# A change to a kernel

A Trainium2 kernel in raw Bass. Each change is traced through the code before it is run; then its result is given, and at the end why.

## The inputs

From the reference program:

~~~python
kernel_name = 'mk_xattn_seq_d1_seqx_r2_aae670'
_drawn_inputs = setup_inputs
def setup_inputs(seed: int=0):
    np.random.seed(seed)
    _w = jnp.asarray
    def _rec_inputs():
        import jax
        import jax.numpy as jnp
        _rk = jax.random.key(seed)
        x = -0.000125 + 0.9999 * jax.random.normal(jax.random.fold_in(_rk, 1), (8, 100, 1024), jnp.float32)
        _lenS = 100 - jax.random.randint(jax.random.fold_in(_rk, 7), (8,), 0, max(1, 100 // 4) + 1, jnp.int32)
        _lenS2 = 722 - jax.random.randint(jax.random.fold_in(_rk, 8), (8,), 0, max(1, 722 // 4) + 1, jnp.int32)
        _ctx_1024P = jax.random.normal(jax.random.fold_in(_rk, 11), (8, 16, 512), jnp.float32)
        _ctx_1024c = jax.random.dirichlet(jax.random.fold_in(_rk, 511), 0.3 * jnp.ones((16,), jnp.float32), (8, 722))
        _ctx_1024t = jnp.einsum('bsk,bkd->bsd', _ctx_1024c, _ctx_1024P)
        _ctx_1024t = _ctx_1024t * jax.lax.rsqrt(jnp.mean(jnp.square(_ctx_1024t)) + 1e-12) * 0.953939
        ctx_1024 = 4.13588e-05 + 0.999923 * (_ctx_1024t + 0.3 * jax.random.normal(jax.random.fold_in(_rk, 611), (8, 722, 512), jnp.float32))
        return (x, ctx_1024)
    x, ctx_1024 = _rec_inputs()
    def _L0_xattn_setup():
        import jax, jax.numpy as jnp
        import numpy as np
        EPS = 1e-06
        def _rmsnorm(x, w):
            var = jnp.mean(jnp.square(x), axis=-1, keepdims=True)
            return x * jax.lax.rsqrt(var + EPS) * w
        key = jax.random.key(seed)
        ks = jax.random.split(key, 6)
        B, N, M = (4, 2048, 1024)
        d_model, memory_dim = (1024, 512)
        hidden_states = jax.random.normal(ks[0], (B, N, d_model), dtype=jnp.float32)
        memory = jax.random.normal(ks[1], (B, M, memory_dim), dtype=jnp.float32)
        W_mem = jax.random.normal(ks[2], (d_model, memory_dim), dtype=jnp.float32) / np.sqrt(memory_dim)
        W_gate = jax.random.normal(ks[3], (d_model, 2 * d_model), dtype=jnp.float32) / np.sqrt(2 * d_model)
        b_gate = jax.random.normal(ks[4], (d_model,), dtype=jnp.float32) * 0.01
        norm_w = jnp.ones((d_model,), dtype=jnp.float32)
        return {'hidden_states': hidden_states, 'memory': memory, 'W_mem': W_mem, 'W_gate': W_gate, 'b_gate': b_gate, 'norm_w': norm_w}
    _L0_xattn_all = _L0_xattn_setup()
    _L0_xattn_in = {k: v for k, v in _L0_xattn_all.items() if k in ('W_mem', 'W_gate', 'b_gate', 'norm_w')}
    del _L0_xattn_all
    return {'x': x, 'ctx_1024': ctx_1024, 'L0_xattn_W_mem': _L0_xattn_in['W_mem'], 'L0_xattn_W_gate': _L0_xattn_in['W_gate'], 'L0_xattn_b_gate': _L0_xattn_in['b_gate'], 'L0_xattn_norm_w': _L0_xattn_in['norm_w']}
def setup_inputs(seed=0):
    import zlib
    import numpy as np
    out = dict(_drawn_inputs(seed))
    spreads = {'L0_xattn_norm_w': (1.0, 0.2)}
    factors = {'L0_xattn_b_gate': 50.344}
    for name, (base, spread) in spreads.items():
        noise = np.random.default_rng([zlib.crc32(name.encode()), seed]).standard_normal(out[name].shape)
        drawn = base * np.exp(spread * noise) if base else spread * noise
        out[name] = jnp.asarray(drawn.astype(out[name].dtype))
    for name, factor in factors.items():
        out[name] = (out[name] * factor).astype(out[name].dtype)
    return out
~~~

## The kernel

This version passes the check below. Parts that the changes do not touch are left out, as marked.

~~~python
from contextlib import ExitStack
import concourse.bass as bass
from concourse import mybir
B, N, D = 8, 100, 1024
M, C = 722, 512
P = 128
R = B * N
H = R // 2
KD, KC = D // P, C // P
MT = M // P
ML = M - MT * P
MH = M // 2
# ... lines 13 to 34 stand in the diff
    with top:
        def sb(scope, name, shape, dt=F32):
            return scope.enter_context(nc.sbuf_tensor(name, shape, dt))
        def sem(name):
            return top.enter_context(nc.semaphore(name))
        act_hi = sb(top, "act_hi", [P, KD, R], F32R)
        act_lo = sb(top, "act_lo", [P, KD, R], F32R)
        q_hi = sb(top, "q_hi", [P, KC, R], F32R)
        q_lo = sb(top, "q_lo", [P, KC, R], F32R)
        acc = sb(top, "acc", [P, KD, R])
        w_stage = sb(top, "w_stage", [P, 2, WB])
        w_hi = [sb(top, f"w_hi{i}", [P, WB], F32R) for i in range(2)]
        w_lo = [sb(top, f"w_lo{i}", [P, WB], F32R) for i in range(2)]
        ident = sb(top, "ident", [P, P])
        bias_t = sb(top, "bias_t", [P, KD])
        norm_t = sb(top, "norm_t", [P, KD])
        table_probe = sb(top, "table_probe", [P, 1])
# ... lines 52 to 69 left out
        mc = sb(top, "mc", [P, KD, R])
        x_again = sb(top, "x_again", [P, KD, R])
        gate = sb(top, "gate", [P, 2, BANK])
# ... lines 73 to 98 stand in the diff
        cn_in = [sem(f"cn_in{s}") for s in range(2)]
        const_in = sem("const_in")
        xa_in = sem("xa_in")
        stored = sem("stored")
        x_hi_done, x_lo_done = sem("x_hi_done"), sem("x_lo_done")
        w_hi_done, w_lo_done = sem("w_hi_done"), sem("w_lo_done")
        first_hi_done, first_lo_done = sem("first_hi_done"), sem("first_lo_done")
# ... lines 106 to 111 left out
        w_used = sem("w_used")
# ... lines 113 to 117 left out
        mc_made = sem("mc_made")
        gate_made = sem("gate_made")
        mean_made = sem("mean_made")
# ... lines 121 to 127 left out
        gx_saved = sem("gx_saved")
        mc_saved = sem("mc_saved")
        gate_summed = sem("gate_summed")
        gate_done = sem("gate_done")
        gated, fused = sem("gated"), sem("fused")
# ... lines 133 to 152 stand in the diff
            def load_x(k):
                sp.dma_start(acc[:, k, :], xT[k * P:(k + 1) * P, :]).then_inc(x_in[k], 16)
            def load_w(j, src, slot):
                if not isinstance(j, int) or j >= 2:
                    sp.wait_ge(w_lo_done, j - 1)
                sp.dma_start(w_stage[:, slot, :], src).then_inc(w_in[slot], 16)
# ... lines 159 to 165 left out
            def load_ctx(b, first=False):
# ... lines 167 to 170 left out
                if not first:
                    sp.wait_ge(cn_lo_done, 2 * b)
# ... lines 173 to 176 left out
            sp.dma_start(acc[:, 0, 0:H], xT[0:P, 0:H]).then_inc(x_first_in, 16)
            for i in range(2):
                cols = slice(i * C // 2, (i + 1) * C // 2)
# ... lines 180 to 186 stand in the diff
            load_x(4)
            load_x(5)
            load_w(2, w_mem[2], 0)
# ... lines 190 to 194 left out
            sp.dma_start(bias_t[:, :], b_gate).then_inc(const_in, 16)
# ... lines 196 to 211 left out
            load_w(J_MC + 3, w_mem_t[3], 1)
            load_w(J_G2, w_gate_mc[0], 0)
            sp.wait_ge(mc_made, 1)
# ... lines 215 to 232 stand in the diff
            def halves(hi, lo, k):
                return [(hi[:, k, h * H:(h + 1) * H], lo[:, k, h * H:(h + 1) * H]) for h in range(2)]
            pe.wait_ge(idle_work_set, 1)
            for _ in range(WARM_UP):
                nc.tensor.matmul(bank(7, P), idle_work[:, :], idle_work[:, :], start=True, stop=True)
# ... lines 238 to 253 stand in the diff
                    for c in range(KC):
                        done = three([bank(c, H), bank(c + 4, H)], w_tile(k // 2 % 2, k % 2 * 4 + c),
                                     halves(act_hi, act_lo, k), False, False)
                else:
                    for h in range(2):
                        for c in range(KC):
                            done = three([bank(c + 4 * h, H)], w_tile(k // 2 % 2, k % 2 * 4 + c),
                                         halves(act_hi, act_lo, k)[h:h + 1], False, True)
                            if (h, c) != (1, KC - 1):
# ... lines 263 to 277 stand in the diff
                    pe.wait_ge(w_lo_done, J_GX + 1 + b)
                    fill(0)
                pe.wait_ge(ct_lo_done, 2 * b + 2)
                pe.wait_ge(qb_copied, 2 * b + 2)
                for h in range(2):
                    at = h * (MH - 1)
                    for k in range(KC):
                        for lhs, rhs, part in ((qb_hi, ct_hi, 0), (qb_hi, ct_lo, 1), (qb_lo, ct_hi, 2)):
                            done = nc.tensor.matmul(bank(h, MH + 1, N), lhs[:, k, :],
# ... lines 287 to 302 left out
                for t in range(MT + 1):
                    if t in (0, 3):
                        pe.wait_ge(cn_lo_done, 2 * b + 1 + t // 3)
                    rows = P if t < MT else ML
                    for lhs, rhs, part in ((pt_hi, cn_hi, 0), (pt_hi, cn_lo, 1), (pt_lo, cn_hi, 2)):
                        done = nc.tensor.matmul(bank(PCB, C, N), lhs[0:rows, t, :], rhs[0:rows, t, :],
                                                start=t == 0 and part == 0, stop=t == MT and part == 2)
                done.then_inc(pc_made, 1)
                fill(3)
                pe.wait_ge(pc_scaled, b + 1)
                for c in range(KC):
                    done = nc.tensor.transpose(bank(PTB5, N, P, c * N), pc[:, c * P:(c + 1) * P],
                                               ident[0:N, 0:N])
                done.then_inc(pcT_made, 1)
            pe.wait_ge(consts_set, 1)
            pe.wait_ge(q_lo_done, KC)
# ... lines 319 to 327 stand in the diff
                    if free:
                        pe.wait_ge(mc_saved, 2 * q + u - 1)
                    for k in range(KC):
                        done = three([bank(2 * u, H), bank(2 * u + 1, H)], w_tile(slot, u * KC + k),
                                     halves(q_hi, q_lo, k), k == 0, k == KC - 1)
                    done.then_inc(mc_made, 1)
            pe.wait_ge(w_lo_done, J_MC + 1)
            for h in range(2):
                pe.wait_ge(at_lo_done, B // 2 if h == 0 else B)
                for k in range(KC):
                    done = three([bank(h, H)], w_tile(0, k), [halves(q_hi, q_lo, k)[h]], k == 0, k == KC - 1)
            done.then_inc(mc_made, 1)
            pe.wait_ge(gx_saved, 2 * B)
            mc_block(0, 0, False, first_tile=1)
            mc_block(1, 1, True)
# ... lines 343 to 398 stand in the diff
                act.wait_ge(w_in[slot], 8 * (j - slot) + 16)
                if free is not None:
                    act.wait_ge(*free)
                elif not isinstance(j, int) or j >= 2:
                    act.wait_ge(w_used, j - 1)
                home = slot if home is None else home
                nc.scalar.activation(w_hi[home][:, :], w_stage[:, slot, :], ACT.Copy).then_inc(w_hi_done, 1)
            def split_x(k):
                act.wait_ge(x_in[k], 16)
                nc.scalar.activation(act_hi[:, k, :], acc[:, k, :], ACT.Copy).then_inc(x_hi_done, 1)
# ... lines 409 to 415 left out
            def split_ctx(b, part):
# ... lines 417 to 421 left out
                else:
                    act.wait_ge(cn_in[1], 32 * b + 32)
                    nc.scalar.activation(cn_hi[:, 3:MT, :], cn_stage[:, 3:MT, :], ACT.Copy)
                    nc.scalar.activation(cn_hi[0:ML, MT, :], cn_stage[0:ML, MT, :],
                                         ACT.Copy).then_inc(cn_hi_done, 1)
            act.wait_ge(x_first_in, 16)
            nc.scalar.activation(act_hi[:, 0, 0:H], acc[:, 0, 0:H], ACT.Copy).then_inc(first_hi_done, 1)
            for i in range(2):
                cols = slice(i * C // 2, (i + 1) * C // 2)
                act.wait_ge(w_first_in[i], 16)
                nc.scalar.activation(w_hi[0][:, cols], w_stage[:, 0, cols], ACT.Copy).then_inc(first_hi_done, 1)
            act.wait_ge(x_in[0], 16)
# ... lines 434 to 440 stand in the diff
            split_x(4)
            split_w(2, 0)
            split_x(5)
# ... lines 444 to 465 left out
            def save_gate(b):
                nc.scalar.activation(acc[:, bass.ds(b, 1), 0:H].rearrange("p k r -> p (k r)"), bank(GXB, H),
                                     ACT.Copy).then_inc(gx_saved, 1)
            def step(b, slot, more):
                act.wait_ge(neg_top_set, b + 1)
                nc.scalar.activation(probs[:, :].rearrange("p (h m) -> p h m", h=2), scores, ACT.Exp,
                                     bias=neg_top[:, :], scale=float(D) ** -0.5,
                                     accum_out=row_sum[:, :]).then_inc(exp_done, 1)
                split_w(J_GX + 1 + b, 1 - slot)
                if not isinstance(b, int) or b > 0:
                    split_ctx(b, 1)
                if more:
                    copy_q(b + 1)
                act.wait_ge(probsT_made, b + 1)
                nc.scalar.activation(pt_hi[:, 0:MT, :], bank(PTB, MT * N).rearrange("p (t n) -> p t n", n=N),
                                     ACT.Copy)
                nc.scalar.activation(pt_hi[0:ML, MT, :], bank(PTB5, N, ML, KC * N), ACT.Copy).then_inc(pt_hi_done, 1)
                if more:
                    split_ctxT(b + 1)
                act.wait_ge(pc_made, b + 1)
                act.wait_ge(inv_set, b + 1)
                nc.scalar.activation(pc[:, :], bank(PCB, C, N), ACT.Copy,
                                     scale=row_inv[:, :]).then_inc(pc_scaled, 1)
                act.wait_ge(pcT_made, b + 1)
                if more:
                    save_gate(b)
                nc.scalar.activation(q_hi[:, :, bass.ds(b * N, N)],
                                     bank(PTB5, KC * N).rearrange("p (c n) -> p c n", n=N),
# ... lines 494 to 500 stand in the diff
            step(1, 1, True)
            with act.Fori(1, B // 2 - 1) as i:
                step(2 * i, 0, True)
# ... lines 504 to 509 left out
            def mc_tile(k, u):
                act.wait_ge(mc_made, k + 1)
                src = ps[:, 2 * u * BANK:(2 * u + 2) * BANK].rearrange("p (h m) -> p h m", h=2)[:, :, 0:H]
                nc.scalar.activation(act_hi[:, bass.ds(k, 1), :].rearrange("p k (h r) -> p (k h) r", h=2), src,
                                     ACT.Copy)
# ... lines 515 to 526 stand in the diff
                mc_tile(2 * q + 1, 1)
                if q < 2:
                    split_w(J_MC + 2 + q, q, (mc_made, 2 * q + 2))
# ... lines 530 to 572 stand in the diff
                return nc.vector.tensor_tensor(out, whole, hi.bitcast(F32), ALU.subtract)
            def split_w(j, slot, home=None):
                dve.wait_ge(w_hi_done, j + 1)
                home = slot if home is None else home
                minus(w_lo[home][:, :], w_stage[:, slot, :], w_hi[home][:, :]).then_inc(w_lo_done, 1)
            def split_x(k):
                dve.wait_ge(x_hi_done, k + 1)
                minus(act_lo[:, k, :], acc[:, k, :], act_hi[:, k, :]).then_inc(x_lo_done, 1)
# ... lines 581 to 585 left out
            def split_ctx(b, part):
# ... lines 587 to 589 left out
                else:
                    minus(cn_lo[:, 3:MT, :], cn_stage[:, 3:MT, :], cn_hi[:, 3:MT, :])
                    minus(cn_lo[0:ML, MT, :], cn_stage[0:ML, MT, :], cn_hi[0:ML, MT, :]).then_inc(cn_lo_done, 1)
            nc.vector.memset(idle_work[:, :], 0.0).then_inc(idle_work_set, 1)
            dve.wait_ge(first_hi_done, 1)
            minus(act_lo[:, 0, 0:H], acc[:, 0, 0:H], act_hi[:, 0, 0:H]).then_inc(first_lo_done, 1)
            for i in range(2):
                cols = slice(i * C // 2, (i + 1) * C // 2)
                dve.wait_ge(first_hi_done, i + 2)
                minus(w_lo[0][:, cols], w_stage[:, 0, cols], w_hi[0][:, cols]).then_inc(first_lo_done, 1)
            dve.wait_ge(x_hi_done, 1)
# ... lines 601 to 607 stand in the diff
            split_x(4)
            split_w(2, 0)
            split_x(5)
# ... lines 611 to 628 left out
            def save_gate(b):
                dve.wait_ge(w_used, J_GX + 1 + b)
                nc.vector.tensor_copy(acc[:, bass.ds(b, 1), H:R].rearrange("p k r -> p (k r)"),
                                      bank(GXB + 1, H)).then_inc(gx_saved, 1)
            def step(b, slot, more):
                for h in range(2):
                    dve.wait_ge(scores_made, 2 * b + h + 1)
                    nc.vector.reduce_max(top_score[:, h:h + 1], bank(h, MH + 1, N), AX.X).then_inc(top_found, 1)
                dve.wait_ge(top_found, 2 * b + 2)
                nc.vector.tensor_scalar(neg_top[:, :], top_score[:, 0:1], top_score[:, 1:2],
                                        -float(D) ** -0.5, ALU.max, ALU.mult).then_inc(neg_top_set, 1)
                if more:
                    copy_q(b + 1)
                split_w(J_GX + 1 + b, 1 - slot)
                dve.wait_ge(exp_done, b + 1)
                nc.vector.reciprocal(row_inv[:, :], row_sum[:, :]).then_inc(inv_set, 1)
                dve.wait_ge(pt_hi_done, b + 1)
                minus(pt_lo[:, 0:MT, :], bank(PTB, MT * N).rearrange("p (t n) -> p t n", n=N), pt_hi[:, 0:MT, :])
                minus(pt_lo[0:ML, MT, :], bank(PTB5, N, ML, KC * N), pt_hi[0:ML, MT, :]).then_inc(pt_lo_done, 1)
                if not isinstance(b, int) or b > 0:
                    split_ctx(b, 1)
                if more:
                    split_ctxT(b + 1)
                if more:
                    save_gate(b)
                dve.wait_ge(at_hi_done, b + 1)
# ... lines 655 to 661 stand in the diff
            step(1, 1, True)
            with dve.Fori(1, B // 2 - 1) as i:
                step(2 * i, 0, True)
# ... lines 665 to 668 left out
            dve.wait_ge(mc_made, 1)
            nc.vector.memset(mean_w[:, :], 1.0 / D).then_inc(mean_w_set, 1)
# ... lines 671 to 677 stand in the diff
                    .then_inc(mc_lo_done, 1)
            def split_gate_w(t):
                split_w(J_G2 + t, t % 2, W_HOME[t])
            for q in range(KD // 2):
                mc_tile(2 * q, 0)
                mc_tile(2 * q + 1, 1)
                if q < 2:
# ... lines 685 to 724 stand in the diff
                    split_gate_w(SPLIT_AT[n])
                gate_times(n)
                if n > 0:
                    sum_squares(n - 1)
                fuse(n)
            sum_squares(END0)
# ... lines 731 to 784 stand in the diff
    from concourse.bass_utils import run_bass_kernel_spmd
    x, ctx, wm, wg = (np.asarray(a) for a in (x, ctx_1024, L0_xattn_W_mem, L0_xattn_W_gate))
    wg = wg.reshape(KD, P, 2, KD, P).transpose(2, 0, 4, 3, 1)
    arrays = {
# ... lines 789 to 797 left out
    }
    arrays = {k: np.ascontiguousarray(v) for k, v in arrays.items()}
# ... lines 800 to 806 stand in the diff
~~~

## The check

Each version is built for the chip and then run in the instruction-level simulator with its race detector on. The run must end, and the outputs must be finite and agree with the reference within bounds. A version can fail by a data race, a semaphore race, a deadlock, NaN or inf, wrong values, a read of memory that it has not written, or a refusal by the build. The simulator fills memory that was never written with NaN and refuses most reads of bytes that still belong to an earlier tile.

## Change 1, to the kernel above

~~~diff
--- before.py
+++ after.py
@@ -13,22 +13,20 @@
 BANK = 512
 WB = KD * P
 EPS = 1e-6
-WARM_UP = 34
-PARTS = ((0, 512), (512, 800))
-CHUNKS = ((4, 128), (3, 96))
-SP_STORES = ((0, 0, 2), (0, 2, 4), (0, 4, 6), (0, 6, 8), (1, 0, 2), (1, 4, 6))
-ACT_STORES = ((1, 2, 4), (1, 6, 8))
+WARM_UP = 27
+FIRST, CHUNK = 512, 96
+ROWS2, LATE = (R - FIRST) // CHUNK, R - CHUNK
 J_MEM = 0
 J_GX = J_MEM + KD // 2
 J_MC = J_GX + KD
 J_G2 = J_MC + KD // 2
-BOTH = 3
-STEPS = [(t, g) for t in range(BOTH) for g in range(2)] + [(t, g) for g in range(2) for t in range(BOTH, KD)]
+STEPS = [(0, 0, FIRST), (0, FIRST, R)] + [(t, 0, FIRST) for t in range(1, KD)] \
+    + [(t, FIRST, R) for t in range(1, KD - 1)] + [(KD - 1, FIRST, LATE), (KD - 1, LATE, R)]
 LAST = len(STEPS) - 1
-W_HOME = (2, 0, 1, 3, 4, 5, 2, 0)
-SPLIT_AT = {0: 2, 2: 3, 4: 4, 6: 5, 7: 6, 8: 7}
-END0 = STEPS.index((KD - 1, 0))
-def build(nc, xT, ctxT, ctxN, w_mem, w_gate_x, w_mem_t, w_gate_mc, b_gate, norm_w, outT):
+END0 = STEPS.index((KD - 1, 0, FIRST))
+W_HOME = (2, 6, 0, 3, 4, 5, 1, 2)
+SPLIT_AT = {n: n + 2 for n in range(KD - 2)}
+def build(nc, xT, ctxT, ctxN, w_mem, w_gate_x, w_mem_t, w_gate_mc, b_gate, norm_w, outT, out_rows):
     F32, F32R = mybir.dt.float32, mybir.dt.float32r
     ALU, ACT, AX = mybir.AluOpType, mybir.ActivationFunctionType, mybir.AxisListType
     top = ExitStack()
@@ -73,26 +71,33 @@
         square = sb(top, "square", [P, 2, BANK])
         square_sum = sb(top, "square_sum", [P, R])
         mean_w = sb(top, "mean_w", [P, 1])
-        eps_t = sb(top, "eps_t", [P, 1])
         ones = sb(top, "ones", [P, P])
-        minus_half = sb(top, "minus_half", [P, 4])
-        rms = [sb(top, f"rms{g}", [rows, n]) for g, (n, rows) in enumerate(CHUNKS)]
-        rms_diag = [sb(top, f"rms_diag{g}", [rows, n, rows]) for g, (n, rows) in enumerate(CHUNKS)]
+        minus_half = sb(top, "minus_half", [P, FIRST // P])
+        rms = sb(top, "rms", [P, FIRST // P])
+        rms_late = sb(top, "rms_late", [CHUNK, ROWS2])
+        rms_diag = sb(top, "rms_diag", [P, FIRST // P, P])
         w_hi.append(sb(top, "w_hi2", [P, WB], F32R))
         w_lo.append(sb(top, "w_lo2", [P, WB], F32R))
         q_flat = [a.rearrange("p k r -> p (k r)") for a in (q_hi, q_lo)]
         for i in range(3):
             w_hi.append(q_flat[0][:, i * WB:(i + 1) * WB])
             w_lo.append(q_flat[1][:, i * WB:(i + 1) * WB])
+        w_hi.append(sb(top, "w_hi3", [P, WB], F32R))
+        w_lo.append(sb(top, "w_lo3", [P, WB], F32R))
+        row_out = x_again.rearrange("p k r -> p (k r)")[0:CHUNK, 0:ROWS2 * D]
         ps = top.enter_context(nc.psum_tensor("ps", [P, 8 * BANK], F32))
         def bank(i, cols, rows=P, at=0):
             return ps[0:rows, i * BANK + at:i * BANK + at + cols]
         scores = ps[0:N, 0:2 * (BANK + 1)].rearrange("p (h m) -> p h m", h=2)[:, :, 0:MH]
         GXB, PTB, PTB5, PCB = 2, 4, 5, 6
-        G2B, RIB = 4, (7, 0)
-        def mean_at(g, i):
-            return bank(6, 1, P, i) if g == 0 else bank(1 + i, 1, CHUNKS[1][1])
+        G2B, RIB, GLB = 4, 3, 7
+        def late_mean(i, n=1):
+            return bank(6, n, CHUNK, 8 + i) if i < ROWS2 - 1 else bank(7, n, CHUNK)
+        def gate_bank(n):
+            r0, r1 = STEPS[n][1:]
+            return bank(G2B + n % 2, r1 - r0) if n < LAST else bank(GLB, r1 - r0, P, r0 - FIRST)
         x_in = [sem(f"x_in{k}") for k in range(KD)]
+        x_second_in, second_hi_done, second_lo_done = sem("x_second_in"), sem("second_hi_done"), sem("second_lo_done")
         x_first_in, w_first_in = sem("x_first_in"), [sem(f"w_first_in{i}") for i in range(2)]
         w_in = [sem(f"w_in{s}") for s in range(2)]
         ct_in = [sem(f"ct_in{s}") for s in range(2)]
@@ -133,20 +138,19 @@
         squared, weighted = sem("squared"), sem("weighted")
         summed = sem("summed")
         mean_copied = sem("mean_copied")
-        rooted = sem("rooted")
+        rooted, late_rooted = sem("rooted"), sem("late_rooted")
         diag_done = sem("diag_done")
         inv_made = sem("inv_made")
         mean_w_set = sem("mean_w_set")
-        out_done = [sem(f"out_done{g}") for g in range(2)]
-        std_set, last_squared = sem("std_set"), sem("last_squared")
+        late_mean_made = sem("late_mean_made")
+        late_squared = sem("late_squared")
+        turned = sem("turned")
+        out_done = sem("out_done")
+        row_left, row_right = sem("row_left"), sem("row_right")
         ct_rows = ctxT.rearrange("b c m -> (b c) m")
         cn_rows = ctxN.rearrange("b m c -> (b m) c")
         wgx_rows = w_gate_x.rearrange("t p n -> (t p) n")
         out_v = outT.rearrange("(k p) r -> p k r", p=P)
-        def store(eng, g, k, k_end):
-            rows = slice(*PARTS[g])
-            eng.wait_ge(out_done[g], k_end)
-            eng.dma_start(out_v[:, k:k_end, rows], acc[:, k:k_end, rows]).then_inc(stored, 16)
         block = top.enter_context(nc.Block())
         @block.sync
         def _(sp):
@@ -180,7 +184,8 @@
                 sp.dma_start(w_stage[:, 0, cols], w_mem[0][:, cols]).then_inc(w_first_in[i], 16)
             sp.dma_start(acc[:, 0, H:R], xT[0:P, H:R]).then_inc(x_in[0], 16)
             sp.dma_start(w_stage[:, 0, C:WB], w_mem[0][:, C:WB]).then_inc(w_in[0], 16)
-            load_x(1)
+            sp.dma_start(acc[:, 1, 0:H], xT[P:2 * P, 0:H]).then_inc(x_second_in, 16)
+            sp.dma_start(acc[:, 1, H:R], xT[P:2 * P, H:R]).then_inc(x_in[1], 16)
             load_x(2)
             load_w(1, w_mem[1], 1)
             load_x(3)
@@ -215,18 +220,24 @@
             sp.dma_start(x_again[:, :, :], xT.rearrange("(k p) r -> p k r", p=P)).then_inc(xa_in, 16)
             for t in range(1, KD):
                 load_w(J_G2 + t, w_gate_mc[t], t % 2)
-            for args in SP_STORES:
-                store(sp, *args)
-            sp.wait_ge(stored, 16 * len(SP_STORES + ACT_STORES))
+            for k in range(0, KD, 2):
+                sp.wait_ge(out_done, k + 2)
+                sp.dma_start(out_v[:, k:k + 2, :], acc[:, k:k + 2, 0:FIRST]).then_inc(stored, 16)
+            for i in range(ROWS2):
+                sp.wait_ge(row_left, i + 1)
+                sp.wait_ge(row_right, i + 1)
+                sp.dma_start(out_rows[i * CHUNK:(i + 1) * CHUNK, :],
+                             row_out[:, i * D:(i + 1) * D]).then_inc(stored, 16)
+            sp.wait_ge(stored, 16 * (KD // 2 + ROWS2))
         @block.tensor
         def _(pe):
-            def three(outs, weight, stream, first, last):
+            def three(outs, weight, stream, first, last, onto=False):
                 (wh, wl), done = weight, None
                 for wgt, part in ((wh, 0), (wh, 1), (wl, 0)):
                     for h, o in enumerate(outs):
                         done = nc.tensor.matmul(o, wgt, stream[h][part],
                                                 start=first and wgt is wh and part == 0,
-                                                stop=last and wgt is wl)
+                                                stop=last and wgt is wl, skip_group_check=onto)
                 return done
             def w_tile(slot, i):
                 return w_hi[slot][:, i * P:(i + 1) * P], w_lo[slot][:, i * P:(i + 1) * P]
@@ -238,16 +249,32 @@
             for k in range(KD):
                 last_k = k == KD - 1
                 if k == 0:
-                    for h in range(2):
-                        if h == 1:
-                            pe.wait_ge(x_lo_done, 1)
-                        for c in range(KC):
-                            if h == 0 and c % 2 == 0:
-                                pe.wait_ge(first_lo_done, 2 + c // 2)
-                            three([bank(c + 4 * h, H)], w_tile(0, c), halves(act_hi, act_lo, 0)[h:h + 1],
-                                  True, False)
+                    (xh, xl), pairs = halves(act_hi, act_lo, 0)[0], [(c, w_tile(0, c)) for c in range(KC)]
+                    for first in (0, 2):
+                        pe.wait_ge(first_hi_done, 2 + first // 2)
+                        for c, (wh, _) in pairs[first:first + 2]:
+                            nc.tensor.matmul(bank(c, H), wh, xh, start=True, stop=False)
+                        pe.wait_ge(first_lo_done, 1)
+                        for c, (wh, _) in pairs[first:first + 2]:
+                            nc.tensor.matmul(bank(c, H), wh, xl, start=False, stop=False)
+                        pe.wait_ge(first_lo_done, 2 + first // 2)
+                        for c, (_, wl) in pairs[first:first + 2]:
+                            nc.tensor.matmul(bank(c, H), wl, xh, start=False, stop=False)
+                    pe.wait_ge(x_lo_done, 1)
+                    for c in range(KC):
+                        three([bank(c + 4, H)], w_tile(0, c), halves(act_hi, act_lo, 0)[1:], True, False)
                     continue
-                if k == 1 or k % 2 == 0:
+                if k == 1:
+                    pe.wait_ge(w_lo_done, 1)
+                    pe.wait_ge(second_lo_done, 1)
+                    for c in range(KC):
+                        three([bank(c, H)], w_tile(0, KC + c), halves(act_hi, act_lo, 1)[:1], False, False)
+                    pe.wait_ge(x_lo_done, 2)
+                    for c in range(KC):
+                        done = three([bank(c + 4, H)], w_tile(0, KC + c), halves(act_hi, act_lo, 1)[1:], False, False)
+                    done.then_inc(w_used, 1)
+                    continue
+                if k % 2 == 0:
                     pe.wait_ge(w_lo_done, k // 2 + 1)
                 pe.wait_ge(x_lo_done, k + 1)
                 if not last_k:
@@ -263,15 +290,19 @@
                                 done.then_inc(q_made, 1)
                 if k % 2 == 1:
                     done.then_inc(w_used, 1)
-            def gate_x(slot, k0, k1):
+            def gate_x(slot, k0, k1, keep):
                 for k in range(k0, k1):
-                    last = three([bank(GXB, H), bank(GXB + 1, H)], w_tile(slot, k),
-                                 halves(act_hi, act_lo, k), k == 0, k == KD - 1)
+                    if keep:
+                        outs = [bank(GXB, FIRST), bank(GLB, R - FIRST)]
+                        stream = [(act_hi[:, k, r0:r1], act_lo[:, k, r0:r1]) for r0, r1 in ((0, FIRST), (FIRST, R))]
+                    else:
+                        outs, stream = [bank(GXB, H), bank(GXB + 1, H)], halves(act_hi, act_lo, k)
+                    last = three(outs, w_tile(slot, k), stream, k == 0, k == KD - 1)
                 return last
-            def step(b, slot, cuts):
+            def step(b, slot, cuts, keep=False):
                 def fill(i):
                     if cuts[i] < cuts[i + 1]:
-                        last = gate_x(slot, cuts[i], cuts[i + 1])
+                        last = gate_x(slot, cuts[i], cuts[i + 1], keep)
                         if cuts[i + 1] == KD:
                             last.then_inc(w_used, 1)
                 if cuts[1] > 0:
@@ -319,9 +350,11 @@
             step(0, 0, (0, 2, 5, 7, KD))
             CUTS = (0, 0, 4, 7, KD)
             step(1, 1, CUTS)
-            with pe.Fori(1, B // 2) as i:
+            with pe.Fori(1, B // 2 - 1) as i:
                 step(2 * i, 0, CUTS)
                 step(2 * i + 1, 1, CUTS)
+            step(B - 2, 0, CUTS)
+            step(B - 1, 1, CUTS, keep=True)
             def mc_block(q, slot, free, first_tile=0):
                 pe.wait_ge(w_lo_done, J_MC + 1 + q)
                 for u in range(first_tile, 2):
@@ -343,56 +376,62 @@
             mc_block(2, 0, True)
             mc_block(3, 1, True)
             def gate_mc(n, after=None, work=None):
-                t, g = STEPS[n]
-                r0, r1 = PARTS[g]
+                t, r0, r1 = STEPS[n]
                 pe.wait_ge(w_lo_done, J_G2 + 1 + t)
-                if n >= 2:
+                if 2 <= n < LAST:
                     pe.wait_ge(gate_summed, n - 1)
-                o = bank(G2B + n % 2, r1 - r0)
                 for k in range(KD):
                     if n == 0:
                         pe.wait_ge(mc_lo_done, k + 1)
-                    done = three([o], w_tile(W_HOME[t], k), [(act_hi[:, k, r0:r1], act_lo[:, k, r0:r1])],
-                                 k == 0, k == KD - 1)
+                    done = three([gate_bank(n)], w_tile(W_HOME[t], k), [(act_hi[:, k, r0:r1], act_lo[:, k, r0:r1])],
+                                 k == 0 and n < LAST, k == KD - 1, onto=n == LAST)
                     if k == after:
                         work()
                 done.then_inc(gate_made, 1)
-            def mean_0():
+            def mean_first():
                 pe.wait_ge(summed, END0 + 1)
-                for i in range(CHUNKS[0][0]):
-                    done = nc.tensor.matmul(mean_at(0, i), square_sum[:, i * P:(i + 1) * P], mean_w[:, :],
+                for i in range(FIRST // P):
+                    done = nc.tensor.matmul(bank(6, 1, P, i), square_sum[:, i * P:(i + 1) * P], mean_w[:, :],
                                             start=True, stop=True)
                 done.then_inc(mean_made, 1)
-            def mean_1_most():
-                pe.wait_ge(summed, LAST)
-                n, rows = CHUNKS[1]
-                for i in range(n):
-                    at = PARTS[1][0] + i * rows
-                    nc.tensor.matmul(mean_at(1, i), square_sum[:, at:at + rows], mean_w[:, :],
-                                     start=True, stop=False)
-            def mean_1_rest():
-                pe.wait_ge(last_squared, 1)
-                n, rows = CHUNKS[1]
-                for i in range(n):
-                    done = nc.tensor.matmul(mean_at(1, i), square[:, LAST % 2, i * rows:(i + 1) * rows],
-                                            mean_w[:, :], start=False, stop=True)
-                done.then_inc(mean_made, 1)
-            def inverse(g):
-                n, rows = CHUNKS[g]
-                pe.wait_ge(diag_done, CHUNKS[0][0] + g * CHUNKS[1][0])
-                for i in range(n):
-                    done = nc.tensor.matmul(bank(RIB[g], rows, P, i * rows), ones[0:rows, :], rms_diag[g][:, i, :],
+            def inverse():
+                pe.wait_ge(diag_done, FIRST // P)
+                for i in range(FIRST // P):
+                    done = nc.tensor.matmul(bank(RIB, P, P, i * P), ones[:, :], rms_diag[:, i, :],
                                             start=True, stop=True)
                 done.then_inc(inv_made, 1)
+            def late_sums(i):
+                at = FIRST + i * CHUNK
+                return square_sum[:, at:at + CHUNK]
+            def turn(i):
+                def columns(t0, t1):
+                    for t in range(t0, t1):
+                        at = FIRST + i * CHUNK
+                        done = nc.tensor.transpose(bank(2 * i + t // 4, P, CHUNK, t % 4 * P), acc[:, t, at:at + CHUNK],
+                                                   ident[:, :])
+                    return done
+                pe.wait_ge(weighted, LAST - 1)
+                columns(0, KD - 1)
+                pe.wait_ge(weighted, LAST + (i == ROWS2 - 1))
+                columns(KD - 1, KD).then_inc(turned, 1)
             for n in range(END0 + 2):
                 gate_mc(n)
-            gate_mc(END0 + 2, 4, mean_0)
-            gate_mc(END0 + 3)
-            gate_mc(END0 + 4, 1, lambda: inverse(0))
-            gate_mc(END0 + 5)
-            mean_1_most()
-            mean_1_rest()
-            inverse(1)
+            gate_mc(END0 + 2, 4, mean_first)
+            gate_mc(END0 + 3, 4, inverse)
+            for n in range(END0 + 4, LAST + 1):
+                gate_mc(n)
+            pe.wait_ge(summed, LAST)
+            for i in range(ROWS2 - 1):
+                done = nc.tensor.matmul(late_mean(i), late_sums(i), mean_w[:, :], start=True, stop=True)
+            done.then_inc(late_mean_made, 1)
+            turn(0)
+            pe.wait_ge(late_squared, 1)
+            nc.tensor.matmul(late_mean(ROWS2 - 1), late_sums(ROWS2 - 1), mean_w[:, :], start=True, stop=False)
+            nc.tensor.matmul(late_mean(ROWS2 - 1), square[:, LAST % 2, 0:CHUNK], mean_w[:, :],
+                             start=False, stop=True).then_inc(late_mean_made, 1)
+            pe.wait_ge(out_done, KD)
+            turn(1)
+            turn(2)
         @block.scalar
         def _(act):
             def split_w(j, slot, free=None, home=None):
@@ -434,7 +473,10 @@
             nc.scalar.activation(act_hi[:, 0, H:R], acc[:, 0, H:R], ACT.Copy).then_inc(x_hi_done, 1)
             act.wait_ge(w_in[0], 16)
             nc.scalar.activation(w_hi[0][:, C:WB], w_stage[:, 0, C:WB], ACT.Copy).then_inc(w_hi_done, 1)
-            split_x(1)
+            act.wait_ge(x_second_in, 16)
+            nc.scalar.activation(act_hi[:, 1, 0:H], acc[:, 1, 0:H], ACT.Copy).then_inc(second_hi_done, 1)
+            act.wait_ge(x_in[1], 16)
+            nc.scalar.activation(act_hi[:, 1, H:R], acc[:, 1, H:R], ACT.Copy).then_inc(x_hi_done, 1)
             split_x(2)
             split_w(1, 1)
             split_x(3)
@@ -494,7 +536,7 @@
                                      ACT.Copy).then_inc(at_hi_done, 1)
                 if not more:
                     act.wait_ge(w_used, J_GX + 1 + b)
-                    save_gate(b)
+                    nc.scalar.activation(acc[:, b, 0:FIRST], bank(GXB, FIRST), ACT.Copy).then_inc(gx_saved, 1)
                 if more:
                     split_ctx(b + 1, 0)
             step(0, 0, True)
@@ -515,12 +557,12 @@
                 nc.scalar.activation(mc[:, bass.ds(k, 1), :].rearrange("p k (h r) -> p (k h) r", h=2), src,
                                      ACT.Copy).then_inc(mc_saved, 1)
             def split_gate_w(t):
-                if t < 3:
-                    free = (mc_made, (1, 6, KD)[t])
-                elif t < 6:
-                    free = (mc_made, KD)
+                if t < 2:
+                    free = (mc_made, 1)
+                elif t < 7:
+                    free = (mc_made, 6 if t == 2 else KD)
                 else:
-                    free = (gate_made, 2 * (t - 6) + 2)
+                    free = (gate_made, 2)
                 split_w(J_G2 + t, t % 2, free, W_HOME[t])
             for q in range(KD // 2):
                 mc_tile(2 * q, 0)
@@ -530,43 +572,43 @@
                 else:
                     split_gate_w(q - 2)
             def sigmoid(n):
-                t, g = STEPS[n]
-                act.wait_ge(gate_summed, n + 1)
-                part = gate[:, n % 2, 0:PARTS[g][1] - PARTS[g][0]]
-                nc.scalar.activation(part, part, ACT.Sigmoid, bias=bias_t[:, t:t + 1]).then_inc(gate_done, 1)
+                t, r0, r1 = STEPS[n]
+                part = gate[:, n % 2, 0:r1 - r0]
+                if n < LAST:
+                    act.wait_ge(gate_summed, n + 1)
+                else:
+                    act.wait_ge(gate_made, n + 1)
+                nc.scalar.activation(part, part if n < LAST else gate_bank(n), ACT.Sigmoid,
+                                     bias=bias_t[:, t:t + 1]).then_inc(gate_done, 1)
             def weigh(n):
-                t, g = STEPS[n]
-                rows = acc[:, t, slice(*PARTS[g])]
-                nc.scalar.activation(rows, rows, ACT.Copy, scale=norm_t[:, t:t + 1]).then_inc(weighted, 1)
+                t, r0, r1 = STEPS[n]
+                nc.scalar.activation(acc[:, t, r0:r1], acc[:, t, r0:r1], ACT.Copy,
+                                     scale=norm_t[:, t:t + 1]).then_inc(weighted, 1)
             def finish(n):
-                t, g = STEPS[n]
+                t, r0, r1 = STEPS[n]
                 act.wait_ge(fused, n + 1)
                 if n >= 2:
                     act.wait_ge(summed, n - 1)
-                nc.scalar.activation(square[:, n % 2, 0:PARTS[g][1] - PARTS[g][0]], acc[:, t, slice(*PARTS[g])],
-                                     ACT.Square).then_inc(squared, 1)
+                nc.scalar.activation(square[:, n % 2, 0:r1 - r0], acc[:, t, r0:r1], ACT.Square).then_inc(squared, 1)
                 act.wait_ge(squared, n + 1)
                 weigh(n)
             for n in range(LAST + 1):
                 if n in SPLIT_AT:
                     split_gate_w(SPLIT_AT[n])
-                if n in (END0 + 1, LAST):
+                if n == END0 + 1 or n >= LAST - 1:
                     finish(n - 1)
                     sigmoid(n)
                 else:
                     sigmoid(n)
                     if n > 0:
                         finish(n - 1)
-            act.wait_ge(mean_w_set, 5)
-            nc.scalar.activation(table_probe[:, :], mean_w[:, :], ACT.Sqrt)
-            act.wait_ge(mean_made, 2)
-            n, rows = CHUNKS[1]
-            means = ps[0:rows, BANK:(1 + n) * BANK].rearrange("p (i m) -> p i m", i=n)[:, :, 0]
-            nc.scalar.activation(rms[1][:, :], means, ACT.Sqrt, bias=eps_t[0:rows, :]).then_inc(std_set, 1)
-            act.wait_ge(last_squared, 1)
+            act.wait_ge(late_squared, 1)
             weigh(LAST)
-            for args in ACT_STORES:
-                store(act, *args)
+            for i in range(ROWS2):
+                act.wait_ge(late_rooted, min(i // (ROWS2 - 1), 1) + 1)
+                act.wait_ge(turned, i + 1)
+                nc.scalar.activation(row_out[:, i * D:i * D + BANK], bank(2 * i, BANK, CHUNK), ACT.Copy,
+                                     scale=rms_late[:, i:i + 1]).then_inc(row_left, 1)
         @block.vector
         def _(dve):
             def minus(out, whole, hi):
@@ -601,7 +643,10 @@
             minus(act_lo[:, 0, H:R], acc[:, 0, H:R], act_hi[:, 0, H:R]).then_inc(x_lo_done, 1)
             dve.wait_ge(w_hi_done, 1)
             minus(w_lo[0][:, C:WB], w_stage[:, 0, C:WB], w_hi[0][:, C:WB]).then_inc(w_lo_done, 1)
-            split_x(1)
+            dve.wait_ge(second_hi_done, 1)
+            minus(act_lo[:, 1, 0:H], acc[:, 1, 0:H], act_hi[:, 1, 0:H]).then_inc(second_lo_done, 1)
+            dve.wait_ge(x_hi_done, 2)
+            minus(act_lo[:, 1, H:R], acc[:, 1, H:R], act_hi[:, 1, H:R]).then_inc(x_lo_done, 1)
             split_x(2)
             split_w(1, 1)
             split_x(3)
@@ -655,7 +700,8 @@
                 minus(q_lo[:, :, bass.ds(b * N, N)], bank(PTB5, KC * N).rearrange("p (c n) -> p c n", n=N),
                       q_hi[:, :, bass.ds(b * N, N)]).then_inc(at_lo_done, 1)
                 if not more:
-                    save_gate(b)
+                    dve.wait_ge(w_used, J_GX + 1 + b)
+                    nc.vector.tensor_copy(acc[:, b, FIRST:LATE], bank(GLB, LATE - FIRST)).then_inc(gx_saved, 1)
                 if more:
                     split_ctx(b + 1, 0)
             step(0, 0, True)
@@ -671,7 +717,6 @@
             nc.vector.memset(ones[:, :], 1.0).then_inc(mean_w_set, 1)
             nc.vector.memset(minus_half[:, :], -0.5).then_inc(mean_w_set, 1)
             nc.vector.memset(square_sum[:, :], 0.0).then_inc(mean_w_set, 1)
-            nc.vector.memset(eps_t[:, :], EPS).then_inc(mean_w_set, 1)
             def mc_tile(k, u):
                 dve.wait_ge(mc_saved, k + 1)
                 minus(*(a[:, bass.ds(k, 1), :].rearrange("p k r -> p (k r)") for a in (act_lo, mc, act_hi)))\
@@ -685,40 +730,41 @@
                     split_w(J_MC + 2 + q, q)
                 else:
                     split_gate_w(q - 2)
-            dve.wait_ge(mean_w_set, 5)
+            dve.wait_ge(mean_w_set, 4)
             dve.wait_ge(xa_in, 16)
             def sum_squares(n):
-                rows = square_sum[:, slice(*PARTS[STEPS[n][1]])]
+                rows = square_sum[:, slice(*STEPS[n][1:])]
                 dve.wait_ge(squared, n + 1)
                 if n > 0:
                     dve.wait_ge(summed, n)
                 nc.vector.tensor_tensor(rows, rows, square[:, n % 2, 0:rows.shape[1]], ALU.add).then_inc(summed, 1)
             def gate_sum(n):
-                t, g = STEPS[n]
-                rows = acc[:, t, slice(*PARTS[g])]
+                t, r0, r1 = STEPS[n]
                 dve.wait_ge(gate_made, n + 1)
-                nc.vector.tensor_tensor(gate[:, n % 2, 0:rows.shape[1]], bank(G2B + n % 2, rows.shape[1]), rows,
+                nc.vector.tensor_tensor(gate[:, n % 2, 0:r1 - r0], gate_bank(n), acc[:, t, r0:r1],
                                         ALU.add).then_inc(gate_summed, 1)
             def gate_times(n):
-                t, g = STEPS[n]
-                rows = mc[:, t, slice(*PARTS[g])]
-                part = gate[:, n % 2, 0:rows.shape[1]]
+                t, r0, r1 = STEPS[n]
+                part = gate[:, n % 2, 0:r1 - r0]
                 dve.wait_ge(gate_done, n + 1)
-                nc.vector.tensor_tensor(part, part, rows, ALU.mult).then_inc(gated, 1)
+                nc.vector.tensor_tensor(part, part, mc[:, t, r0:r1], ALU.mult).then_inc(gated, 1)
             def fuse(n):
-                t, g = STEPS[n]
-                rows, xa_rows = (a[:, t, slice(*PARTS[g])] for a in (acc, x_again))
+                t, r0, r1 = STEPS[n]
                 dve.wait_ge(gated, n + 1)
-                nc.vector.tensor_tensor(rows, gate[:, n % 2, 0:rows.shape[1]], xa_rows, ALU.add).then_inc(fused, 1)
-            def diagonals(g):
-                n, rows = CHUNKS[g]
-                for i in range(n):
-                    nc.vector.tensor_scalar(rms_diag[g][:, i, :], ident[0:rows, 0:rows], rms[g][:, i:i + 1], None,
+                nc.vector.tensor_tensor(acc[:, t, r0:r1], gate[:, n % 2, 0:r1 - r0], x_again[:, t, r0:r1],
+                                        ALU.add).then_inc(fused, 1)
+            def late_mean_plus_eps(late, first, n):
+                dve.wait_ge(late_mean_made, late + 1)
+                nc.vector.tensor_scalar(rms_late[:, first:first + n], late_mean(first, n), EPS, None,
+                                        ALU.add).then_inc(mean_copied, 1)
+            def diagonals():
+                dve.wait_ge(rooted, 1)
+                for i in range(FIRST // P):
+                    nc.vector.tensor_scalar(rms_diag[:, i, :], ident[:, :], rms[:, i:i + 1], None,
                                             ALU.mult).then_inc(diag_done, 1)
-            def output(k, n_tiles, g):
-                rows = acc[:, k:k + n_tiles, slice(*PARTS[g])]
-                inv = bank(RIB[g], rows.shape[2]).rearrange("p (o r) -> p o r", o=1).to_broadcast(rows.shape)
-                nc.vector.tensor_tensor(rows, rows, inv, ALU.mult).then_inc(out_done[g], n_tiles)
+            def output(k):
+                rows = acc[:, k, 0:FIRST]
+                nc.vector.tensor_tensor(rows, rows, bank(RIB, FIRST), ALU.mult).then_inc(out_done, 1)
             for n in range(END0 + 1):
                 gate_sum(n)
                 if n in SPLIT_AT:
@@ -731,54 +777,53 @@
             gate_sum(END0 + 1)
             gate_times(END0 + 1)
             fuse(END0 + 1)
+            dve.wait_ge(mean_made, 1)
+            nc.vector.tensor_scalar(rms[:, :], bank(6, FIRST // P), EPS, None, ALU.add).then_inc(mean_copied, 1)
+            diagonals()
             gate_sum(END0 + 2)
-            dve.wait_ge(mean_made, 1)
-            nc.vector.tensor_scalar(rms[0][:, :], bank(6, CHUNKS[0][0]), EPS, None, ALU.add).then_inc(mean_copied, 1)
+            sum_squares(END0 + 1)
             gate_times(END0 + 2)
-            sum_squares(END0 + 1)
             fuse(END0 + 2)
-            gate_sum(END0 + 3)
-            gate_times(END0 + 3)
-            sum_squares(END0 + 2)
-            fuse(END0 + 3)
-            dve.wait_ge(rooted, 1)
-            diagonals(0)
-            gate_sum(END0 + 4)
-            gate_times(END0 + 4)
-            sum_squares(END0 + 3)
-            fuse(END0 + 4)
-            dve.wait_ge(weighted, END0 + 1)
-            dve.wait_ge(inv_made, 1)
-            for k in range(3):
-                output(k, 1, 0)
-            sum_squares(END0 + 4)
-            gate_sum(LAST)
-            output(3, 1, 0)
+            done = 0
+            for n in range(END0 + 3, LAST):
+                gate_sum(n)
+                sum_squares(n - 1)
+                gate_times(n)
+                fuse(n)
+                if n == END0 + 3:
+                    dve.wait_ge(weighted, END0 + 1)
+                    dve.wait_ge(inv_made, 1)
+                if n == LAST - 1:
+                    sum_squares(n)
+                while done < min(KD, 2 * (n - END0 - 2)):
+                    output(done)
+                    done += 1
             gate_times(LAST)
+            late_mean_plus_eps(0, 0, ROWS2 - 1)
             fuse(LAST)
+            part = acc[:, KD - 1, LATE:R]
             dve.wait_ge(fused, LAST + 1)
-            part = acc[:, STEPS[LAST][0], slice(*PARTS[1])]
-            nc.vector.tensor_tensor(square[:, LAST % 2, 0:part.shape[1]], part, part,
-                                    ALU.mult).then_inc(last_squared, 1)
-            output(4, 1, 0)
-            output(5, 1, 0)
-            dve.wait_ge(std_set, 1)
-            nc.vector.reciprocal(rms[1][:, :], rms[1][:, :]).then_inc(rooted, 1)
-            dve.wait_ge(rooted, 2)
-            diagonals(1)
-            output(6, 2, 0)
-            dve.wait_ge(weighted, LAST + 1)
-            dve.wait_ge(inv_made, 2)
-            for k in range(0, KD, 2):
-                output(k, 2, 1)
+            nc.vector.tensor_tensor(square[:, LAST % 2, 0:CHUNK], part, part, ALU.mult).then_inc(late_squared, 1)
+            for i in range(ROWS2):
+                if i == ROWS2 - 1:
+                    late_mean_plus_eps(1, i, 1)
+                dve.wait_ge(late_rooted, min(i // (ROWS2 - 1), 1) + 1)
+                dve.wait_ge(turned, i + 1)
+                nc.vector.tensor_scalar(row_out[:, i * D + BANK:(i + 1) * D], bank(2 * i + 1, BANK, CHUNK),
+                                        rms_late[:, i:i + 1], None, ALU.mult).then_inc(row_right, 1)
         @block.gpsimd
         def _(pool):
             nc.gpsimd.memset(ident[:, :], 0.0).then_inc(ident_zeroed, 1)
             pool.wait_ge(ident_zeroed, 1)
             nc.gpsimd.affine_select(out=ident[:, :], in_=ident[:, :], compare_op=ALU.not_equal, fill=1.0,
                                     base=0, pattern=[[-1, P]], channel_multiplier=1).then_inc(consts_set, 1)
+            pool.wait_ge(mean_w_set, 4)
             pool.wait_ge(mean_copied, 1)
-            nc.gpsimd.tensor_tensor(rms[0][:, :], rms[0][:, :], minus_half[:, :], ALU.pow).then_inc(rooted, 1)
+            nc.gpsimd.tensor_tensor(rms[:, :], rms[:, :], minus_half[:, :], ALU.pow).then_inc(rooted, 1)
+            for late, first, n in ((0, 0, ROWS2 - 1), (1, ROWS2 - 1, 1)):
+                pool.wait_ge(mean_copied, late + 2)
+                part = rms_late[:, first:first + n]
+                nc.gpsimd.tensor_tensor(part, part, minus_half[0:CHUNK, 0:n], ALU.pow).then_inc(late_rooted, 1)
 def kernel(x, ctx_1024, L0_xattn_W_mem, L0_xattn_W_gate, L0_xattn_b_gate, L0_xattn_norm_w):
     import numpy as np
     import concourse.bacc as bacc
@@ -800,7 +845,8 @@
     nc = bacc.Bacc("TRN2", target_bir_lowering=False, num_devices=1)
     args = [nc.dram_tensor(k, v.shape, mybir.dt.from_np(v.dtype), kind="ExternalInput").ap()
             for k, v in arrays.items()]
-    out = nc.dram_tensor("outT", (D, R), mybir.dt.float32, kind="ExternalOutput").ap()
-    build(nc, *args, out)
-    got = run_bass_kernel_spmd(nc, [arrays], core_ids=[0]).results[0]["outT"]
-    return np.ascontiguousarray(got.T).reshape(B, N, D)
+    out = nc.dram_tensor("outT", (D, FIRST), mybir.dt.float32, kind="ExternalOutput").ap()
+    out_rows = nc.dram_tensor("out_rows", (R - FIRST, D), mybir.dt.float32, kind="ExternalOutput").ap()
+    build(nc, *args, out, out_rows)
+    got = run_bass_kernel_spmd(nc, [arrays], core_ids=[0]).results[0]
+    return np.concatenate([got["outT"].T, got["out_rows"]]).reshape(B, N, D)
~~~

### Trace

1. The hunks in order.
- Constants: FIRST=512, CHUNK=96, ROWS2=3, LATE=704, new STEPS, W_HOME and SPLIT_AT.
- Buffers: `eps_t` goes; single tensors `rms`, `rms_late` and `rms_diag` replace the lists `rms` and `rms_diag`; `w_hi3`/`w_lo3` and the view `row_out` over `x_again` are added.
- Banks: RIB=3, GLB=7, late means in banks 6 and 7.
- Semaphores: `x_second_in`, `second_*`, `late_*`, `turned`, `row_*`; `out_done` becomes a single one.
- SP: x tile 1 arrives in halves; stores are four column stores and three row stores.
- PE: k=0 and k=1 reordered; `keep` for step 7; `gate_mc`, means, inverse and `turn`.
- ACT, DVE and Pool: matching splits, saves, tail and pow.
- Host: a second output `out_rows`.

2. Indices. n=0 and 1 are t=0; n=2..8 are t=1..7 over 0:512, so END0=8. n=9..14 are t=1..6 over 512:800; n=15 is (7,512,704) and n=16 is (7,704,800), so LAST=16.

3. Start. `first_hi_done` is 1 after the x half, then 2 and 3 after weight columns 0:256 and 256:512. PE waits 2 for tiles 0,1 and 3 for tiles 2,3. `first_lo_done` at 1 covers `act_lo`, 2 and 3 the `w_lo` halves. Each bank gets start=True first, then two additions. For k=1, `w_tile(0, KC + c)` is covered by `w_lo_done` 1, half 0 by `second_lo_done` 1, half 1 by `x_lo_done` 2. The early `continue` still passes `done.then_inc(w_used, 1)`, so `w_used` reaches 4 here and 12 after the gates.

4. Do the kept gate columns survive in bank 7? Step 7 writes bank 2 with 512 columns and bank 7 with 288, start at k=0. After `w_used` 12, ACT copies bank 2 to `acc[:, 7, 0:512]` and DVE copies bank 7 columns 0:192 to `acc[:, 7, 512:704]`. Columns 192:288 stay. The printed users afterwards, up to `gate_mc(16)`, are `mc_block` (banks 0..3), gates 4 and 5, means 6, inverse 3. `gate_mc(16)` writes `bank(7, 96, P, 192)` with start False at every k. The Trainium skill's PSUM page says a matmul without `first_mm` adds where the bit is set; the kept matmuls set those bits, and no later start hits bank 7 first. PE waited `gx_saved` 16, so the DVE read is finished too.

5. Does `sigmoid(16)` read or overwrite something live? It waits `gate_made` 17 and reads bank 7. Its output is gate slot 0, last read by `fuse(14)`. `finish(15)` runs before it and waits `fused` 16. Closed.

6. Weight homes. t=0 goes to 2 and t=1 to 6, both after `mc_made` 1. t=2 goes to 0 after 6, since block 2 is slot 0's last reader. t=3,4,5 go into the q space and t=6 to 1, all after 8. t=7 returns to 2 after `gate_made` 2, and n=0,1 are the only t=0 steps. Splits stay in order: t=0,1 in the mc loop, t=2..7 at n=0..5. `gate_mc(t+1)` needs split t, which follows only `gate_sum(t-2)`, so no cycle appears.

7. Space. The printed top tensors up to `table_probe` are 51200+25600+25600+8192+16384+512+64+4 = 127556 bytes. The later group is 25600·2+4096·2+3200+4+512+16+16+12+2048+8192+8192 = 81584, giving 209140, against about 212,800. Lines 52 to 69 are left out. The context tensors used there could not coexist with this group: three ct tensors at 11552 and three cn at 12288 alone are 71520. They evidently share the space through `scope`. Any small remainder held in `top` is not visible; about 3,700 bytes are left.
The new `w_hi3` may lie over attention buffers. Its first write follows `mc_made` 1, which PE gives after `at_lo_done` 8, and PE's attention reads precede that in program order. The memsets and `x_again` also wait for `mc_made` 1.

8. First-part norm. `summed` 9 releases `mean_first` inside `gate_mc(10)`; DVE, having done `fuse(9)`, adds EPS; Pool waits `mean_w_set` 4, and exactly four memsets remain; `rooted` 1 releases four diagonals; the inverse enters bank 3 during `gate_mc(11)`, while the open gate group is in bank 5. Outputs need `weighted` 9, given by `finish(8)` in ACT's n=9. The outputs after n=11,12,13,14 number 2,4,6,8.

9. Can DVE and ACT block each other? At n=10, `sum_squares(9)` needs `finish(9)`, behind `sigmoid(10)`, whose `gate_sum(10)` is already issued. At n=14, `sum_squares(13)` likewise follows. At n=15, `sum_squares(14)` meets `finish(14)` placed first, then `gate_times(15)` gets `sigmoid(15)`; `sum_squares(15)` gets `finish(15)`, which needs `fused` 16 and `summed` 14. It runs through, and `summed` is 16.

10. Tail. PE takes means 0,1 into bank 6 columns 8,9 after `summed` 16; the second start clears bits, not data. DVE reads them before `fuse(16)`, without PE needing that fuse. Then `late_squared` 1 frees PE to use bank 7 column 0: the sigmoid's read came before `gate_done` 17, thus before the fuse. Chunk 2 combines `square_sum[704:800]` for t=0..6 with the last square. `square` slot 0 was last read by `sum_squares(14)`, and `sum_squares(15)` waited `summed` 15.

11. Transposes. `turn(i)` puts eight [96,128] blocks into banks 2i and 2i+1. `weighted` 15 covers t=0..6, 16 covers 512:704, 17 covers 704:800. Does turn(1) destroy the inverse in bank 3? `pe.wait_ge(out_done, KD)` bars that. Turn(2) reuses gate banks 4,5, whose last read precedes `late_squared`. ACT reads the even bank and DVE the odd; PE is meanwhile in another pair. `mean_copied` 2 and 3 and `late_rooted` 1 and 2 match the order.

12. Do row writes spoil `x_again`? `row_out` is its first 3072 elements, tiles 0..3; the final fuse precedes `late_squared`, awaited by ACT, and DVE itself awaited `fused` 17. The last weighing also follows that square's read. Stores wait both row semaphores; `stored` totals 16·7. Host shapes (512,1024) and (288,1024) join to 800 rows.

13. Every suspicion met a closing line. The riskiest new access is the start=False accumulation onto bank 7 in `gate_mc(16)`, closed by the kept start at k=0 in step 7, `gx_saved` 16 and the absence of another printed bank 7 writer between step 7 and `gate_mc(16)`. The residual doubt is the hidden allocations and the builder's acceptance of `skip_group_check`. The forecast is that the check is passed.

Verdict before the run: it passes the check (chance of passing: 85 in 100).

### Result

The version passed the check. It also gave the right result on a Trainium2 chip.

## Why change 1 passed

A near version deadlocked:

~~~text
DeadlockException: Deadlock detected!
simulate(): machine quiescent with 42 timeline(s) still parked — deadlock:
  core 0 I-1701: parked on SemWait { wait: SyncWait { sync_type: semaphore, id: 170, ant_name: Some("diag_done"), wait_mode: sem_ge_imm, wait_value: Some(4), wait_reg: None }, receive_overhead_ns: 29 }
  core 0 I-2292: parked on SemWait { wait: SyncWait { sync_type: semaphore, id: 160, ant_name: Some("gate_summed"), wait_mode: sem_ge_imm, wait_value: Some(11), wait_reg: None }, receive_overhead_ns: 8 }
  core 0 I-238: parked on SemWait { wait: SyncWait { sync_type: semaphore, id: 176, ant_name: Some("out_done"), wait_mode: sem_ge_imm
~~~

From that version to this one:

~~~diff
--- before.py
+++ after.py
@@ -232,5 +232,5 @@
         @block.tensor
         def _(pe):
-            def three(outs, weight, stream, first, last):
+            def three(outs, weight, stream, first, last, onto=False):
                 (wh, wl), done = weight, None
                 for wgt, part in ((wh, 0), (wh, 1), (wl, 0)):
@@ -238,5 +238,5 @@
                         done = nc.tensor.matmul(o, wgt, stream[h][part],
                                                 start=first and wgt is wh and part == 0,
-                                                stop=last and wgt is wl)
+                                                stop=last and wgt is wl, skip_group_check=onto)
                 return done
             def w_tile(slot, i):
@@ -385,5 +385,5 @@
                         pe.wait_ge(mc_lo_done, k + 1)
                     done = three([gate_bank(n)], w_tile(W_HOME[t], k), [(act_hi[:, k, r0:r1], act_lo[:, k, r0:r1])],
-                                 k == 0 and n < LAST, k == KD - 1)
+                                 k == 0 and n < LAST, k == KD - 1, onto=n == LAST)
                     if k == after:
                         work()
@@ -780,7 +780,7 @@
             dve.wait_ge(mean_made, 1)
             nc.vector.tensor_scalar(rms[:, :], bank(6, FIRST // P), EPS, None, ALU.add).then_inc(mean_copied, 1)
-            sum_squares(END0 + 1)
             diagonals()
             gate_sum(END0 + 2)
+            sum_squares(END0 + 1)
             gate_times(END0 + 2)
             fuse(END0 + 2)
~~~

The easiest place to break is the crossing of the DVE and ACT queues at n=10. ACT takes the `else` branch at n=10: `sigmoid(10)` waits `gate_summed` 11, and only afterwards `finish(9)` raises `squared` to 10. DVE therefore has to issue `gate_sum(END0 + 2)` before `sum_squares(END0 + 1)`, which waits `squared` 10. This version does so.

The near version had `sum_squares(END0 + 1)` ahead of `diagonals()` and `gate_sum(END0 + 2)`. DVE then waited for `squared` 10, ACT for `gate_summed` 11, and neither could move. The message shows I-2292 on `gate_summed` 11, which fits ACT's `sigmoid(10)`. I-1701 on `diag_done` 4 fits PE inside `inverse`, since the diagonals also stood behind the blocked sum. I-238 on `out_done` is likely SP's store. DVE's own wait on `squared` follows from the order in the code; the printed part of the message does not show it.

The rule, that a queue's later increment cannot free its own earlier wait, comes from the code's order and the message. The `skip_group_check=onto` edits play no part in this cycle; the near version was built without them and reached the simulator, but it stopped before `gate_mc(16)`, so what the simulator does there without them is not shown.

The trace in hindsight. The forecast was right. Step 9 decided it: "behind sigmoid(10), whose gate_sum(10) is already issued" is the very order that the near version broke. Step 7 rested on left-out lines: the context tensors' shapes, their scope, and anything else kept in `top`. The pass settles that the build found room and accepted `skip_group_check`, the two doubts left open in step 13. The chip result also supports the accumulation onto bank 7 in step 4.

To carry over. When steps are reordered in a software pipeline between two engines, write out both queues at each step where the order changes, and check that every wait's increment stands on the other queue ahead of any wait that depends on it in return.
